# A change to a kernel

A Trainium2 kernel in raw Bass. Each change is traced through the code before it is run; then its result is given, and at the end why.

## The inputs

The reference program's inputs, by name, type and shape:

~~~text
L0_attn_u: float32 [4, 512, 128]
L0_attn_in_proj_w: float32 [560, 128]
L0_attn_conv_w: float32 [128, 1, 4]
L0_attn_conv_b: float32 [128]
L0_attn_out_proj_w: float32 [128, 144]
L0_attn_ln_g: float32 [128]
L0_attn_ln_b: float32 [128]
L0_attn_gn_g: float32 [128]
L0_attn_gn_b: float32 [128]
L0_attn_A_log: float32 [128, 16]
L0_attn_D: float32 [128]
L0_ffn_centroids: float32 [16, 128]
L0_ffn_expert_biases: float32 [16]
L0_ffn_Wr: float32 [16, 128, 128]
L0_ffn_br: float32 [16, 128]
L0_ffn_Ws: float32 [2, 128, 128]
L0_ffn_bs: float32 [2, 128]
~~~

## The kernel

This version passes the check below. Parts that the changes do not touch are left out, as marked.

~~~python
from contextlib import ExitStack
import numpy as np
import concourse.bass as bass
from concourse import mybir
F32 = mybir.dt.float32
BF16 = mybir.dt.bfloat16
ALU = mybir.AluOpType
ACT = mybir.ActivationFunctionType
AX = mybir.AxisListType.X
B, L, D = 4, 512, 128
DS, KW, GN = 16, 4, 8
E = 16
TT = L // 128
NI = D // DS
NG = D // NI
NQ = 4
SP3 = 3
RING = 2 * NQ
EPS = 1e-5
XP = L + KW - 1
C_ID, C_AVG, C_Y, C_S, C_B, C_G, C_END = np.cumsum([0, 128, 128, NQ * 32, 32, NQ * NI, E]).tolist()
W_DT, W_X, W_Z, W_SG, W_B, W_C, W_CEN, W_END = np.cumsum([0] + [D] * 6 + [E]).tolist()
O_RES, O_Y, O_S, O_END = np.cumsum([0] + [D] * 3).tolist()
(V_CW, V_CB, V_LG, V_LB, V_GG, V_GB, V_D, V_BS, V_A, V_EB, V_END) = np.cumsum(
    [0, KW, 1, 1, 1, 1, 1, 1, 2, NG, E]).tolist()
def mamba_moe(nc, x, xT, const, vec, w_in, w_out, w_r, w_s, b_r, out):
    with ExitStack() as ctx:
        def sb(name, shape, dt=F32):
            return ctx.enter_context(nc.sbuf_tensor(name, shape, dt))
        def pb(name):
            return ctx.enter_context(nc.psum_tensor(name, [128, L], F32))
        def sem(name):
            return ctx.enter_context(nc.semaphore(name))
# ... lines 34 to 52 left out
        def v(i, n=1):
            return vecs[:, i:i + n]
# ... lines 55 to 62 left out
        b_row = sb("b_row", [128, 2 * L])
        c_row = sb("c_row", [128, 2 * L])
        g_parts = sb("g_parts", [SP3 * E, 2 * L], BF16)
        g_ch = sb("g_ch", [E, 2 * L])
        dt_parts = sb("dt_parts", [SP3 * 32, NQ, 2 * L], BF16)
        u_parts = sb("u_parts", [SP3 * 32, NQ, 2 * L], BF16)
# ... lines 69 to 72 left out
        xh_tok = sb("xh_tok", [128, TT, D])
# ... lines 74 to 79 left out
        dt3 = sb("dt3", [128, SP3, L], BF16); u3 = sb("u3", [128, SP3, L], BF16)
# ... lines 81 to 117 left out
        S = {n: sem(n) for n in names}
        def cols(b):
            return bass.ts(b, L)
        def slot(b):
            return bass.ts(b % 2, L)
        def stepno(b, g):
            return b * NG + (g + 1)
        def isfirst(b):
            return isinstance(b, int) and b == 0
        def wait_apart(eng, *pairs):
            pairs = [(name, val if isinstance(val, int) else eng.compute_val(val)) for name, val in pairs]
            eng.wait_ge(S["set_dve"], 1)
            for name, val in pairs:
                eng.wait_ge(S[name], val)
        block = ctx.enter_context(nc.Block())
        @block.sync
        def _(eng):
            eng.dma_start(x_tok[:, 0:TT, :], x[0].rearrange("(t p) d -> p t d", p=128)).then_inc(S["x0_in"], 16)
            eng.dma_start(vecs[:, :], vec).then_inc(S["vec_in"], 16)
            eng.dma_start(cst[:, :], const).then_inc(S["cst_in"], 16)
            eng.dma_start(win[:, :], w_in).then_inc(S["win_in"], 16)
            eng.dma_start(ws[:, :, :], w_s).then_inc(S["ws_in"], 16)
            for b in range(1, B):
                eng.dma_start(x_tok[:, b * TT:(b + 1) * TT, :],
                              x[b].rearrange("(t p) d -> p t d", p=128)).then_inc(S["x_in"], 16)
            eng.dma_start(wr[:, :, :], w_r).then_inc(S["wr_in"], 16)
            eng.dma_start(br[:, :], b_r).then_inc(S["br_in"], 16)
            eng.dma_start(wout[:, :], w_out).then_inc(S["wout_in"], 16)
            eng.dma_start(x_ch[:, :], xT).then_inc(S["xch_in"], 16)
            def stack(n):
                for src, dst, lo, rdy in ((dt3, dt_parts, "dt_lo", "dt_parts_rdy"), (u3, u_parts, "u_lo", "u_parts_rdy")):
                    wait_apart(eng, (lo, n + 1))
                    for j in range(NQ):
                        for s in range(SP3):
                            eng.dma_start(dst[32 * s:32 * s + 32, j, slot(n)],
                                          src[32 * j:32 * j + 32, s, :]).then_inc(S[rdy], 16)
            def store(b):
                wait_apart(eng, ("o3_rdy", b + 1))
                eng.dma_start(out[:, cols(b)], o3[:, :]).then_inc(S["out_done"], 16)
            stack(0)
            stack(1)
# ... lines 159 to 162 left out
            store(B - 1)
            eng.wait_ge(S["out_done"], 16 * B)
        @block.vector
        def _(dve):
            def inc(ins, name):
                ins.then_inc(S[name], 1)
# ... lines 169 to 173 left out
            dve.tensor_tensor(bias_sh[:, :], v(V_BS), v(V_BS + 1), ALU.add).then_inc(S["set_dve"], 1)
            def ln1_a(n):
                if isfirst(n):
                    dve.wait_ge(S["x0_in"], 16)
                else:
                    dve.wait_ge(S["x_in"], 16 * (B - 1))
                for t in range(TT):
                    last = dve.bn_stats(st1[:, t, :], x_tok[:, n * TT + t, :])
                inc(last, "ln1_stats")
            def ln1_b(n):
                wait_apart(dve, ("ln1_stats", n + 1))
                for t in range(TT):
                    last = dve.bn_aggr(mv1[:, t, :], st1[:, t, :])
                inc(last, "ln1_mv")
            def ln1_c(n):
                dve.wait_ge(S["ln1_rstd"], n + 1)
                if not isfirst(n):
                    dve.wait_ge(S["pe_h"], n)
                for t in range(TT):
                    last = dve.tensor_scalar(xn_tok[:, t, :], x_tok[:, n * TT + t, :], mv1[:, t, 0:1], r1[:, t:t + 1],
                                             ALU.subtract, ALU.mult)
                inc(last, "xn_tok_rdy")
            def ln2_a(n):
                dve.wait_ge(S["xn_tok_rdy"], n + 1)
                for t in range(TT):
                    last = dve.bn_stats(st2[:, t, :], xn_tok[:, t, :])
                inc(last, "ln2_stats")
            def ln2_b(n):
                wait_apart(dve, ("ln2_stats", n + 1))
                for t in range(TT):
                    last = dve.bn_aggr(mv2[:, t, :], st2[:, t, :])
                inc(last, "ln2_mv")
            def ln2_c(n):
                dve.wait_ge(S["ln2_rstd"], n + 1)
                for t in range(TT):
                    last = dve.tensor_scalar(xh_tok[:, t, :], xn_tok[:, t, :], mv2[:, t, 0:1], r2[:, t:t + 1],
                                             ALU.subtract, ALU.mult)
                inc(last, "xh_tok_rdy")
            def bc_e(t2):
                return t2[:, :].unsqueeze(2).to_broadcast([128, TT, E])
            def rt1(n):
                dve.wait_ge(S["pe_score"], n + 1)
                inc(dve.tensor_tensor(sc[:, :, :], work[:, 0:TT * E].rearrange("p (t e) -> p t e", e=E),
                                      v(V_EB, E).unsqueeze(1).to_broadcast([128, TT, E]), ALU.add), "rt_sc")
            def rt2(n):
                dve.wait_ge(S["rt_sc"], n + 1)
                inc(dve.tensor_reduce(mx[:, :], sc[:, :, :], AX, ALU.max), "rt_mx")
            def rt3(n):
                dve.wait_ge(S["rt_mx"], n + 1)
                inc(dve.tensor_tensor(scm[:, :, :], sc[:, :, :], bc_e(mx), ALU.subtract), "rt_scm")
            def rt4(n):
                dve.wait_ge(S["rt_exp"], n + 1)
                inc(dve.tensor_reduce(sm[:, :], se[:, :, :], AX, ALU.add), "rt_sum")
            def rt5(n):
                dve.wait_ge(S["rt_sum"], n + 1)
                inc(dve.reciprocal(rs[:, :], sm[:, :]), "rt_rcp")
            def rt6(n):
                dve.wait_ge(S["rt_rcp"], n + 1)
                inc(dve.tensor_tensor(pr[:, :, :], se[:, :, :], bc_e(rs), ALU.mult), "rt_pr")
            def rt7(n):
                wait_apart(dve, ("rt_pr", n + 1))
                for t in range(TT):
                    last = dve.max(top8[:, t, :], pr[:, t, :])
                inc(last, "rt_top")
            def rt8(n):
                dve.wait_ge(S["rt_top"], n + 1)
                inc(dve.tensor_copy(top2[:, :, 0:2], top8[:, :, 0:2]), "rt_top2")
            def rt9(n):
                wait_apart(dve, ("rt_top2", n + 1))
                for t in range(TT):
                    last = dve.match_replace(rest[:, t, :], top2[:, t, :], pr[:, t, :], 0.0)
                inc(last, "rt_rest")
            def rt10(n):
                dve.wait_ge(S["rt_rest"], n + 1)
                if not isfirst(n):
                    dve.wait_ge(S["pe_gch"], n)
                inc(dve.tensor_tensor(gate[:, :, :], pr[:, :, :], rest[:, :, :], ALU.subtract), "rt_gate")
            def rt11(n):
                dve.wait_ge(S["rt_gate"], n + 1)
                inc(dve.tensor_copy(gate3[:, :, 0, :], gate[:, :, :]), "rt_hi")
            def rt12(n):
                dve.wait_ge(S["rt_hi"], n + 1)
                inc(dve.tensor_tensor(gres[:, :, :], gate[:, :, :], gate3[:, :, 0, :], ALU.subtract), "rt_res")
            def rt13(n):
                dve.wait_ge(S["rt_res"], n + 1)
                inc(dve.tensor_copy(gate3[:, :, 1, :], gres[:, :, :]), "rt_mid")
            def rt14(n):
                dve.wait_ge(S["rt_mid"], n + 1)
                inc(dve.tensor_tensor(gate3[:, :, 2, :], gres[:, :, :], gate3[:, :, 1, :], ALU.subtract), "rt_lo")
            def softplus(n):
                dve.wait_ge(S["sp_ln"], n + 1)
                if not isfirst(n):
                    dve.wait_ge(S["u_lo"], n)
                inc(dve.scalar_tensor_tensor(dtv[:, :], work[:, :], 0.0, sp[:, :], ALU.max, ALU.add), "dtv_rdy")
# ... lines 268 to 279 left out
            def inputs(b, g):
                dve.wait_ge(S["u_bc"], stepno(b, g))
                if g == 0:
                    dve.wait_ge(S["b_row_rdy"], b + 1)
                if not (isfirst(b) and g < 2):
                    dve.wait_ge(S["scan_done"], stepno(b, g) - 2)
                inc(dve.tensor_tensor(dbu[:, g % 2, :], u_ps[:, :], b_row[:, slot(b)], ALU.mult), "dbu_rdy")
            def scan(b, g):
                dve.wait_ge(S["da_rdy"], stepno(b, g))
                dve.wait_ge(S["dbu_rdy"], stepno(b, g))
                if not (isfirst(b) and g < RING):
                    dve.wait_ge(S["hc_rdy"], stepno(b, g) - RING)
                    dve.wait_ge(S["sums_done"], b * NQ + g // NQ - 1)
                inc(dve.tensor_tensor_scan(hs[:, g % RING, :], da_ps[g % 2][:, :], dbu[:, g % 2, :], 0.0,
                                           ALU.mult, ALU.add), "scan_done")
            def gated(b, e):
                dve.wait_ge(S["g_bc"], stepno(b, e))
                if not (isfirst(b) and e < 2):
                    dve.wait_ge(S["ffn_done"], stepno(b, e) - 2)
                inc(dve.tensor_tensor(xg[:, e % 2, :], g_ps[:, :], xn_ch[:, cols(b)], ALU.mult), "xg_rdy")
            def ffn_sum(b):
                dve.wait_ge(S["ffn_done"], stepno(b, E - 1))
                dve.wait_ge(S["set_dve"], 3)
                if not isfirst(b):
                    dve.wait_ge(S["gf_rdy"], b)
                inc(dve.scalar_tensor_tensor(fv[:, :], f_ps[:, :], bias_sh[:, :], xn_ch[:, cols(b)], ALU.add, ALU.add),
                    "fv_rdy")
            def y_sum(b):
                dve.wait_ge(S["sums_done"], NQ * b + NQ)
                dve.wait_ge(S["xc_rdy"], b + 1)
                if not isfirst(b):
                    dve.wait_ge(S["yn_rdy"], b)
                inc(dve.scalar_tensor_tensor(yv[:, :], xc[:, slot(b)], v(V_D), y_ps[:, :], ALU.mult, ALU.add), "yv_rdy")
            def s_sum(b):
                dve.wait_ge(S["sgs_rdy"], b + 1)
                if not isfirst(b):
                    dve.wait_ge(S["pe_out"], b)
                inc(dve.tensor_tensor(sv[:, :], s_ps[:, :], sgs[:, slot(b)], ALU.mult), "sv_rdy")
            def gn1(b):
                dve.wait_ge(S["yv_rdy"], b + 1)
                inc(dve.bn_stats(gst[:, :], yv[:, :]), "gn_stats")
            def gn2(b):
                wait_apart(dve, ("gn_stats", b + 1))
                inc(dve.bn_aggr(gmv[:, :], gst[:, :]), "gn_mv")
            def gn3(b):
                dve.wait_ge(S["pe_gmu"], b + 1)
                inc(dve.tensor_copy(gm[:, :], work[:, 0:2]), "gn_mu")
            def gn4(b):
                dve.wait_ge(S["gn_mu"], b + 1)
                inc(dve.tensor_tensor(dm[:, :], gmv[:, 0:1], gm[:, 0:1], ALU.subtract), "gn_dm")
                dve.wait_ge(S["gn_dm"], b + 1)
                inc(dve.tensor_tensor(dm2[:, :], dm[:, :], dm[:, :], ALU.mult), "gn_dm2")
            def gn5(b):
                dve.wait_ge(S["pe_gvar"], b + 1)
                inc(dve.tensor_tensor(gvar[:, :], work[:, 0:1], gm[:, 1:2], ALU.add), "gn_var")
            def gn6(b):
# ... lines 336 to 340 left out
                inc(dve.tensor_tensor(gc[:, :], v(V_GB), gma[:, :], ALU.subtract), "gn_c")
            def plus_u(b):
                dve.wait_ge(S["pe_out"], b + 1)
                if not isfirst(b):
                    dve.wait_ge(S["o2_rdy"], b)
                inc(dve.tensor_tensor(o1[:, :], work[:, :], xn_ch[:, cols(b)], ALU.add), "o1_rdy")
            def sequence(b, before, after):
                n = b + 1
                inputs(b, 0)
                for g in range(NG):
                    if g < NG - 1:
                        inputs(b, g + 1)
                    scan(b, g)
                    if before and g == 0:
                        ffn_sum(b - 1)
                    if before and g == 2:
                        y_sum(b - 1)
                        s_sum(b - 1)
                    gated(b, g)
                    if after:
                        if g == 0:
                            ln1_a(n)
                            ln1_b(n)
                        if g == 1:
                            ln1_c(n)
                            ln2_a(n)
                            ln2_b(n)
                        if g == 2:
                            ln2_c(n)
                        if g == 7:
                            softplus(n)
                        if g == 8:
                            conv(n, 0)
                            conv(n, 1)
                        if g == 9:
                            conv(n, 2)
                            conv(n, 3)
                            rt1(n)
                        if g == 10:
                            rt2(n)
                            rt3(n)
                        if g == 11:
                            rt4(n)
                            rt5(n)
                            rt6(n)
                        if g == 12:
                            rt7(n)
                            rt8(n)
                            rt9(n)
                            rt10(n)
                        if g == 13:
                            rt11(n)
                            rt12(n)
                            rt13(n)
                            rt14(n)
                    if before:
                        if g == 2:
                            gn1(b - 1)
                            gn2(b - 1)
                        if g == 4:
                            gn3(b - 1)
                            gn4(b - 1)
                        if g == 5:
                            gn5(b - 1)
                        if g == 6:
                            gn6(b - 1)
                        if g == 9 and not after:
                            plus_u(b - 1)
                        if g == 8 and after:
                            plus_u(b - 1)
            ln1_a(0)
            ln1_b(0)
            dve.wait_ge(S["cst_in"], 16)
# ... lines 414 to 420 left out
            dve.tensor_copy(sel_ex[:, :, :], cst[0:SP3 * E, C_G:C_G + E].unsqueeze(2).to_broadcast(
                [SP3 * E, E, 128])).then_inc(S["consts_ready"], 1)
            dve.wait_ge(S["ws_in"], 16)
            dve.tensor_tensor(wsum[:, :], ws[:, 0, :], ws[:, 1, :], ALU.add).then_inc(S["set_dve"], 1)
# ... lines 425 to 429 left out
                conv(0, k)
            for rt in (rt1, rt2, rt3, rt4, rt5, rt6, rt7, rt8, rt9, rt10, rt11, rt12, rt13, rt14):
                rt(0)
            sequence(0, False, True)
            with dve.Fori(1, B - 1) as b:
                sequence(b, True, True)
            sequence(B - 1, True, False)
# ... lines 437 to 440 left out
        def _(act):
            def go(name, dst, src, func, **kw):
                act.activation(dst, src, func, **kw).then_inc(S[name], 1)
            def sigmoid(part, n, names, t, src):
                if part == 0:
                    go(names[0], t, src, ACT.Exp, scale=-1.0)
# ... lines 447 to 452 left out
            def rstd(n, need, mid, done, var, t):
                act.wait_ge(S[need], n + 1)
                go(mid, t, var, ACT.Ln, bias=eps_t[:, :])
                act.wait_ge(S[mid], n + 1)
                go(done, t, t, ACT.Exp, scale=-0.5)
            def xn_out(n):
                act.wait_ge(S["pe_xn"], n + 1)
                act.activation(xn_now[:, :], work[:, :], ACT.Copy)
                go("xn_ch_rdy", xn_ch[:, cols(n)], work[:, :], ACT.Copy)
            def h_out(n):
                act.wait_ge(S["pe_h"], n + 1)
                go("h_ch_rdy", h_ch[:, cols(n)], work[:, :], ACT.Identity, scale=v(V_LG), bias=v(V_LB))
            def sp_1(n):
                act.wait_ge(S["pe_dt"], n + 1)
                go("sp_abs", sp[:, :], work[:, :], ACT.Abs)
            def sp_2(n):
                act.wait_ge(S["sp_abs"], n + 1)
                go("sp_exp", sp[:, :], sp[:, :], ACT.Exp, scale=-1.0)
            def sp_3(n):
                act.wait_ge(S["sp_exp"], n + 1)
                go("sp_ln", sp[:, :], sp[:, :], ACT.Ln, bias=one_t[:, :])
            def x_out(n):
                act.wait_ge(S["pe_x"], n + 1)
                act.wait_ge(S["set_dve"], 1)
                go("xpad_rdy", xpad[:, bass.ds(n * XP + KW - 1, L)], work[:, :], ACT.Copy)
            SX = ("sx_e", "sx_l", "sx_rdy")
            def sx(part, n):
                if part == 0:
                    act.wait_ge(S["cv_rdy"], n + 1)
                    if not isfirst(n):
                        act.wait_ge(S["xc_rdy"], n)
                sigmoid(part, n, SX, sxv, cv1[:, :] if part == 0 else sxv)
            def zl_out(n):
                act.wait_ge(S["pe_z"], n + 1)
                if not isfirst(n):
                    act.wait_ge(S["zs_rdy"], n)
                go("zl_rdy", zl[:, :], work[:, :], ACT.Copy)
            def szp(part, n):
                if part == 0:
                    act.wait_ge(S["zl_rdy"], n + 1)
                sigmoid(part, n, ("sz_e", "sz_l", "sz_rdy"), szv, zl[:, :] if part == 0 else szv)
            def sgp(part, n):
                if part == 0:
                    act.wait_ge(S["pe_sg"], n + 1)
                sigmoid(part, n, ("sg_e", "sg_l", "sgs_rdy"), sgv, work[:, :] if part == 0 else sgs[:, slot(n)])
            def sfp(part, b):
                if part == 0:
                    act.wait_ge(S["fv_rdy"], b + 1)
                    if not isfirst(b):
                        act.wait_ge(S["gf_rdy"], b)
                sigmoid(part, b, ("sf_e", "sf_l", "sf_rdy"), sfv, fv[:, :] if part == 0 else sfv)
            def row_out(n, pe, rdy, dst):
                act.wait_ge(S[pe], n + 1)
                go(rdy, dst[:, slot(n)], work[:, :], ACT.Copy)
# ... lines 507 to 514 left out
            def rt_exp(n):
                act.wait_ge(S["rt_scm"], n + 1)
                go("rt_exp", se[:, :, :], scm[:, :, :], ACT.Exp)
            def g_parts_out(n):
                act.wait_ge(S["pe_gparts"], n + 1)
                go("g_parts_rdy", g_parts[:, slot(n)], work_b[0:SP3 * E, 0:L], ACT.Copy)
            def g_ch_out(n):
                act.wait_ge(S["pe_gch"], n + 1)
                go("g_ch_rdy", g_ch[:, slot(n)], work[0:E, :], ACT.Copy)
            def decay(b, g):
                act.wait_ge(S["dt_bc"], stepno(b, g))
                go("da_rdy", da_ps[g % 2][:, :], da_ps[g % 2][:, :], ACT.Exp, scale=a_neg[:, g:g + 1])
            def gn_apply(b):
# ... lines 528 to 531 left out
                go("yn_rdy", yn[:, :], yv[:, :], ACT.Identity, scale=ga[:, :], bias=gc[:, :])
            def hi_dt(n):
                part_hi(n, "dtv_rdy", "dt_hi", dtv, dt3, "dt_parts_rdy")
            def hi_u(n):
                part_hi(n, "uv_rdy", "u_hi", uv, u3, "u_parts_rdy")
            def mid_dt(n):
                part_mid(n, "dt_res", "dt_mid", dtr, dt3)
            def mid_u(n):
                part_mid(n, "u_res", "u_mid", ur, u3)
            def ln_rstd(n, k):
                mv, r = ((mv1, r1), (mv2, r2))[k - 1]
                rstd(n, f"ln{k}_mv", f"ln{k}_log", f"ln{k}_rstd", mv[:, :, 1], r[:, :])
            def sequence(b, before, after):
                n = b + 1
                decay(b, 0)
                for g in range(NG):
                    if g < NG - 1:
                        decay(b, g + 1)
                    if after:
                        if g == 0:
                            ln_rstd(n, 1)
                        if g == 1:
                            ln_rstd(n, 2)
                        if g == 3:
                            xn_out(n)
                        if g == 4:
                            h_out(n)
                        if g == 6:
                            sp_1(n)
                            sp_2(n)
                            sp_3(n)
                        if g == 7:
                            x_out(n)
                            hi_dt(n)
                        if g == 8:
                            mid_dt(n)
                        if g == 9:
                            zl_out(n)
                        if g == 10:
                            sx(0, n)
                            sx(1, n)
                            rt_exp(n)
                            sx(2, n)
                        if g == 11:
                            szp(0, n)
                            szp(1, n)
                            szp(2, n)
                            sgp(0, n)
                            hi_u(n)
                            sgp(1, n)
                        if g == 12:
                            mid_u(n)
                            sgp(2, n)
                            row_out(n, "pe_b", "b_row_rdy", b_row)
                        if g == 13:
                            row_out(n, "pe_c", "c_row_rdy", c_row)
                        if g == 14:
                            g_parts_out(n)
                        if g == 15:
                            g_ch_out(n)
                    if before:
                        if g == 1:
                            sfp(0, b - 1)
                        if g == 2:
                            sfp(1, b - 1)
                            sfp(2, b - 1)
                        if g == 5:
                            rstd(b - 1, "gn_var", "gn_log", "gn_rstd", gvar[:, :], gr[:, :])
                        if g == 6:
                            gn_apply(b - 1)
            act.preload_act_table_set("natural_log_exp_and_others")
            act.wait_ge(S["vec_in"], 16)
            go("set_act", a_neg[:, :], v(V_A, NG), ACT.Exp)
            act.wait_ge(S["set_act"], 1)
# ... lines 606 to 632 left out
            g_parts_out(0)
            g_ch_out(0)
            act.wait_ge(S["set_act"], 2)
            sequence(0, False, True)
            with act.Fori(1, B - 1) as b:
                sequence(b, True, True)
            sequence(B - 1, True, False)
# ... lines 640 to 644 left out
        def _(pool):
            def tt(name, dst, a, b, op):
                pool.tensor_tensor(dst, a, b, op).then_inc(S[name], 1)
            def outputs(b, g):
                waits = [("scan_done", stepno(b, g))]
                if g == 0:
                    waits.append(("c_row_rdy", b + 1))
                if not (isfirst(b) and g < RING):
                    waits.append(("sums_done", b * NQ + g // NQ - 1))
                wait_apart(pool, *waits)
                tt("hc_rdy", hc[:, g % RING, :], hs[:, g % RING, :], c_row[:, slot(b)], ALU.mult)
            def dt_split(n, k):
                pool.wait_ge(S[("dt_hi", "dt_mid")[k]], n + 1)
                if k == 0:
                    tt("dt_res", dtr[:, :], dtv[:, :], dt3[:, 0, :], ALU.subtract)
                else:
                    tt("dt_lo", dt3[:, 2, :], dtr[:, :], dt3[:, 1, :], ALU.subtract)
            def u_split(n, k):
                pool.wait_ge(S[("u_hi", "u_mid")[k]], n + 1)
                if k == 0:
                    tt("u_res", ur[:, :], uv[:, :], u3[:, 0, :], ALU.subtract)
                else:
                    tt("u_lo", u3[:, 2, :], ur[:, :], u3[:, 1, :], ALU.subtract)
            def x_silu(n):
                wait_apart(pool, ("sx_rdy", n + 1), ("cv_rdy", n + 1))
                tt("xc_rdy", xc[:, slot(n)], cv1[:, :], sxv, ALU.mult)
            def x_dt(n):
                wait_apart(pool, ("xc_rdy", n + 1), ("dtv_rdy", n + 1))
                tt("uv_rdy", uv[:, :], dtv[:, :], xc[:, slot(n)], ALU.mult)
# ... lines 674 to 685 left out
            def times_g(b):
                pool.wait_ge(S["o1_rdy"], b + 1)
                pool.wait_ge(S["gf_rdy"], b + 1)
                tt("o2_rdy", o2[:, :], o1[:, :], gf[:, :], ALU.mult)
# ... lines 690 to 693 left out
            def sequence(b, before, after):
                n = b + 1
                for g in range(NG):
                    outputs(b, g)
                    if before:
                        if g == 3:
                            f_silu(b - 1)
                        if g == 7:
                            y_gate(b - 1)
                        if g == 10:
                            times_g(b - 1)
                        if g == 13:
                            plus_x(b - 1)
                    if after:
                        if g == 8:
                            dt_split(n, 0)
                        if g == 9:
                            dt_split(n, 1)
                        if g == 11:
                            x_silu(n)
                            x_dt(n)
                        if g == 12:
                            u_split(n, 0)
                            u_split(n, 1)
                        if g == 14:
                            z_silu(n)
            dt_split(0, 0)
            dt_split(0, 1)
# ... lines 722 to 735 left out
        def _(pe):
            def flip(n, src, rdy, after, done):
                pe.wait_ge(S[rdy], n + 1)
                after()
                for t in range(TT):
                    mm = pe.transpose(work[:, t * 128:(t + 1) * 128], src[:, t, :], ident)
                mm.then_inc(S[done], 1)
            def project(n, w, after, done):
                after()
                pe.matmul(work[:, :], win[:, w:w + D], h_ch[:, cols(n)], start=True, stop=True).then_inc(S[done], 1)
            def last(name, count):
                def wait():
                    pe.wait_ge(S[name], count)
                return wait
            def nothing():
                pass
            def scores(n, after):
                after()
                for t in range(TT):
                    mm = pe.matmul(work[:, t * E:(t + 1) * E], xn_now[:, t * 128:(t + 1) * 128],
                                   win[:, W_CEN:W_CEN + E], start=True, stop=True)
                mm.then_inc(S["pe_score"], 1)
            def gate_parts(n, after):
                wait_apart(pe, ("rt_lo", n + 1))
                after()
                for t in range(TT):
                    mm = pe.transpose(work_b[0:SP3 * E, t * 128:(t + 1) * 128],
                                      gate3[:, t, :, :].rearrange("p s e -> p (s e)"), ident_b[:, :])
                mm.then_inc(S["pe_gparts"], 1)
            def gate_flip(n, after):
                after()
                for t in range(TT):
                    mm = pe.transpose(work[0:E, t * 128:(t + 1) * 128], gate[:, t, :], ident)
                mm.then_inc(S["pe_gch"], 1)
            def spread_dt(b, g):
                if g == 0:
                    pe.wait_ge(S["dt_parts_rdy"], 16 * NQ * SP3 * (b + 1))
                if not (isfirst(b) and g < 2):
                    pe.wait_ge(S["scan_done"], stepno(b, g) - 2)
                q, j = divmod(g, NQ)
                pe.matmul(da_ps[g % 2][:, :], sel_ch[:, q, :, :].rearrange("p n i -> p (n i)"),
                          dt_parts[:, j, slot(b)], start=True, stop=True).then_inc(S["dt_bc"], 1)
            def spread_u(b, g):
                if g == 0:
                    pe.wait_ge(S["u_parts_rdy"], 16 * NQ * SP3 * (b + 1))
                if not (isfirst(b) and g < 1):
                    pe.wait_ge(S["dbu_rdy"], stepno(b, g) - 1)
                q, j = divmod(g, NQ)
                pe.matmul(u_ps[:, :], sel_ch[:, q, :, :].rearrange("p n i -> p (n i)"),
                          u_parts[:, j, slot(b)], start=True, stop=True).then_inc(S["u_bc"], 1)
            def spread_gate(b, e):
                wait_apart(pe, *([("g_parts_rdy", b + 1)] if e == 0 else []),
                           *([] if isfirst(b) and e < 1 else [("xg_rdy", stepno(b, e) - 1)]))
                pe.matmul(g_ps[:, :], sel_ex[:, e, :], g_parts[:, slot(b)], start=True, stop=True).then_inc(S["g_bc"], 1)
            def expert(b, e):
                pe.wait_ge(S["xg_rdy"], stepno(b, e))
                mm = pe.matmul(f_ps[:, :], wr[:, e, :], xg[:, e % 2, :], start=False, stop=(e == E - 1))
                mm.then_inc(S["ffn_done"], 1)
# ... lines 794 to 803 left out
            def sums(b, q):
                pe.wait_ge(S["hc_rdy"], b * NG + NQ * (q + 1))
                if q == 0 and not isfirst(b):
                    pe.wait_ge(S["sv_rdy"], b)
# ... lines 808 to 814 left out
                mm.then_inc(S["sums_done"], 1)
            def gn_mean(b, after):
                pe.wait_ge(S["gn_mv"], b + 1)
                after()
                pe.matmul(work[:, 0:2], g_avg, gmv[:, :], start=True, stop=True).then_inc(S["pe_gmu"], 1)
            def gn_spread(b, after):
                pe.wait_ge(S["gn_dm2"], b + 1)
                after()
                pe.matmul(work[:, 0:1], g_avg, dm2[:, :], start=True, stop=True).then_inc(S["pe_gvar"], 1)
            def project_out(b, after):
                after()
                if isfirst(b):
                    pe.wait_ge(S["wout_in"], 16)
                pe.matmul(work[:, :], wout[:, O_RES:O_RES + D], h_ch[:, cols(b)], start=True, stop=False)
                pe.wait_ge(S["sv_rdy"], b + 1)
                pe.matmul(work[:, :], wout[:, O_S:O_S + D], sv[:, :], start=False, stop=False)
                pe.wait_ge(S["yg_rdy"], b + 1)
                pe.matmul(work[:, :], wout[:, O_Y:O_Y + D], yg[:, :], start=False, stop=True).then_inc(S["pe_out"], 1)
            def sequence(b, before, after):
                n = b + 1
                spread_dt(b, 0)
                spread_u(b, 0)
                spread_dt(b, 1)
                spread_gate(b, 0)
                for g in range(NG):
                    if g < NG - 1:
                        spread_u(b, g + 1)
                    if g < NG - 2:
                        spread_dt(b, g + 2)
                    if before and g == 0:
                        expert(b - 1, E - 1)
                    if before and g == 1:
                        sums(b - 1, NQ - 1)
                    if g == 1:
                        shared(b)
                    if g >= 1:
                        expert(b, g - 1)
                    if g < NG - 1:
                        spread_gate(b, g + 1)
                    if g in (5, 9, 13):
                        sums(b, (g - 5) // 4)
                    if after and g == 3:
                        flip(n, xn_tok, "xn_tok_rdy", last("g_ch_rdy", n), "pe_xn")
                    if after and g == 4:
                        flip(n, xh_tok, "xh_tok_rdy", last("xn_ch_rdy", n + 1), "pe_h")
                    if before and g == 4:
                        gn_mean(b - 1, last("h_ch_rdy", n + 1) if after else last("g_ch_rdy", n))
                    if before and g == 5:
                        gn_spread(b - 1, last("gn_mu", b))
                    if after and g == 6:
                        project(n, W_DT, wait_dt(n, b, before), "pe_dt")
                    if after and g == 7:
                        project(n, W_X, last("dtv_rdy", n + 1), "pe_x")
                    if before and g == 8:
                        project_out(b - 1, last("xpad_rdy", n + 1) if after else last("gn_var", b))
                    if after and g == 9:
                        scores(n, last("o1_rdy", b) if before else last("xpad_rdy", n + 1))
                        project(n, W_Z, last("rt_sc", n + 1), "pe_z")
                    if after and g == 11:
                        project(n, W_SG, last("zl_rdy", n + 1), "pe_sg")
                    if after and g == 12:
                        project(n, W_B, last("sg_e", n + 1), "pe_b")
                    if after and g == 13:
                        project(n, W_C, last("b_row_rdy", n + 1), "pe_c")
                    if after and g == 14:
                        gate_parts(n, last("c_row_rdy", n + 1))
                    if after and g == 15:
                        gate_flip(n, last("g_parts_rdy", n + 1))
            def wait_dt(n, b, before):
                def wait():
                    pe.wait_ge(S["h_ch_rdy"], n + 1)
                    if before:
                        pe.wait_ge(S["gn_var"], b)
                return wait
            pe.wait_ge(S["cst_in"], 16)
            flip(0, xn_tok, "xn_tok_rdy", nothing, "pe_xn")
# ... lines 891 to 899 left out
            pe.wait_ge(S["consts_ready"], 2)
            gate_parts(0, last("sg_e", 1))
            gate_flip(0, last("g_parts_rdy", 1))
            sequence(0, False, True)
            with pe.Fori(1, B - 1) as b:
                sequence(b, True, True)
            sequence(B - 1, True, False)
# ... lines 907 to 911 left out
def kernel(**inputs):
# ... lines 913 to 931 left out
    parts = {name: w[:, lo:hi] for name, lo, hi in (
        ("x", 0, D), ("z", D, 2 * D), ("dt", 2 * D, 3 * D), ("res", 3 * D, 4 * D),
        ("b", 4 * D, 4 * D + DS), ("c", 4 * D + DS, 4 * D + 2 * DS), ("sg", 4 * D + 2 * DS, 4 * D + 3 * DS))}
# ... lines 935 to 954 left out
    args = [nc.dram_tensor(f"in_{k}", val.shape, mybir.dt.from_np(val.dtype), kind="ExternalInput").ap()
            for k, val in arrays.items()]
    args.append(nc.dram_tensor("out_ch", (D, B * L), F32, kind="ExternalOutput").ap())
# ... lines 958 to 961 left out
~~~

## The check

Each version is built for the chip and then run in the instruction-level simulator with its race detector on. The run must end, and the outputs must be finite and agree with the reference within bounds. A version can fail by a data race, a semaphore race, a deadlock, NaN or inf, wrong values, a read of memory that it has not written, or a refusal by the build. The simulator fills memory that was never written with NaN and refuses most reads of bytes that still belong to an earlier tile.

## Change 1, to the kernel above

~~~diff
--- before.py
+++ after.py
@@ -122,6 +122,8 @@
             return bass.ts(b % 2, L)
         def stepno(b, g):
             return b * NG + (g + 1)
+        def ahead(b, g, k):
+            return (b, g + k) if g + k < NG else (b + 1, g + k - NG)
         def isfirst(b):
             return isinstance(b, int) and b == 0
         def wait_apart(eng, *pairs):
@@ -145,10 +147,11 @@
             eng.dma_start(wout[:, :], w_out).then_inc(S["wout_in"], 16)
             eng.dma_start(x_ch[:, :], xT).then_inc(S["xch_in"], 16)
             def stack(n):
-                for src, dst, lo, rdy in ((dt3, dt_parts, "dt_lo", "dt_parts_rdy"), (u3, u_parts, "u_lo", "u_parts_rdy")):
-                    wait_apart(eng, (lo, n + 1))
-                    for j in range(NQ):
-                        for s in range(SP3):
+                for src, dst, rdy, parts in ((dt3, dt_parts, "dt_parts_rdy", ("dt_hi", "dt_mid", "dt_lo")),
+                                             (u3, u_parts, "u_parts_rdy", ("u_hi", "u_mid", "u_lo"))):
+                    for s, part in enumerate(parts):
+                        wait_apart(eng, (part, n + 1))
+                        for j in range(NQ):
                             eng.dma_start(dst[32 * s:32 * s + 32, j, slot(n)],
                                           src[32 * j:32 * j + 32, s, :]).then_inc(S[rdy], 16)
             def store(b):
@@ -346,68 +349,85 @@
                 inc(dve.tensor_tensor(o1[:, :], work[:, :], xn_ch[:, cols(b)], ALU.add), "o1_rdy")
             def sequence(b, before, after):
                 n = b + 1
-                inputs(b, 0)
                 for g in range(NG):
-                    if g < NG - 1:
-                        inputs(b, g + 1)
-                    scan(b, g)
-                    if before and g == 0:
-                        ffn_sum(b - 1)
-                    if before and g == 2:
-                        y_sum(b - 1)
-                        s_sum(b - 1)
-                    gated(b, g)
-                    if after:
+                    if g < NG - 1 or after:
+                        inputs(*ahead(b, g, 1))
+                    if before:
                         if g == 0:
-                            ln1_a(n)
-                            ln1_b(n)
-                        if g == 1:
-                            ln1_c(n)
-                            ln2_a(n)
-                            ln2_b(n)
-                        if g == 2:
-                            ln2_c(n)
-                        if g == 7:
-                            softplus(n)
-                        if g == 8:
-                            conv(n, 0)
-                            conv(n, 1)
-                        if g == 9:
-                            conv(n, 2)
-                            conv(n, 3)
-                            rt1(n)
-                        if g == 10:
-                            rt2(n)
-                            rt3(n)
-                        if g == 11:
-                            rt4(n)
-                            rt5(n)
-                            rt6(n)
-                        if g == 12:
-                            rt7(n)
-                            rt8(n)
-                            rt9(n)
-                            rt10(n)
-                        if g == 13:
-                            rt11(n)
-                            rt12(n)
-                            rt13(n)
-                            rt14(n)
-                    if before:
-                        if g == 2:
-                            gn1(b - 1)
+                            ffn_sum(b - 1)
+                        if g == 3:
                             gn2(b - 1)
                         if g == 4:
                             gn3(b - 1)
-                            gn4(b - 1)
                         if g == 5:
                             gn5(b - 1)
                         if g == 6:
                             gn6(b - 1)
-                        if g == 9 and not after:
+                    if after:
+                        if g == 1:
+                            ln1_b(n)
+                        if g == 2:
+                            ln2_a(n)
+                        if g == 6:
+                            softplus(n)
+                        if g == 8:
+                            rt1(n)
+                        if g == 9:
+                            rt4(n)
+                        if g == 10:
+                            rt7(n)
+                        if g == 11:
+                            rt10(n)
+                        if g == 12:
+                            rt13(n)
+                    scan(b, g)
+                    if before:
+                        if g == 2:
+                            y_sum(b - 1)
+                            s_sum(b - 1)
+                        if g == 4:
+                            gn4(b - 1)
+                        if g == 8:
                             plus_u(b - 1)
-                        if g == 8 and after:
-                            plus_u(b - 1)
+                    if after:
+                        if g == 0:
+                            ln1_a(n)
+                        if g == 2:
+                            ln2_b(n)
+                        if g == 6:
+                            conv(n, 0)
+                        if g == 7:
+                            conv(n, 2)
+                        if g == 8:
+                            rt2(n)
+                        if g == 9:
+                            rt5(n)
+                        if g == 10:
+                            rt8(n)
+                        if g == 11:
+                            rt11(n)
+                        if g == 12:
+                            rt14(n)
+                    gated(b, g)
+                    if before and g == 2:
+                        gn1(b - 1)
+                    if after:
+                        if g == 1:
+                            ln1_c(n)
+                        if g == 3:
+                            ln2_c(n)
+                        if g == 6:
+                            conv(n, 1)
+                        if g == 7:
+                            conv(n, 3)
+                        if g == 8:
+                            rt3(n)
+                        if g == 9:
+                            rt6(n)
+                        if g == 10:
+                            rt9(n)
+                        if g == 11:
+                            rt12(n)
             ln1_a(0)
             ln1_b(0)
             dve.wait_ge(S["cst_in"], 16)
@@ -430,6 +450,7 @@
                 conv(0, k)
             for rt in (rt1, rt2, rt3, rt4, rt5, rt6, rt7, rt8, rt9, rt10, rt11, rt12, rt13, rt14):
                 rt(0)
+            inputs(0, 0)
             sequence(0, False, True)
             with dve.Fori(1, B - 1) as b:
                 sequence(b, True, True)
@@ -543,62 +564,61 @@
                 rstd(n, f"ln{k}_mv", f"ln{k}_log", f"ln{k}_rstd", mv[:, :, 1], r[:, :])
             def sequence(b, before, after):
                 n = b + 1
-                decay(b, 0)
                 for g in range(NG):
-                    if g < NG - 1:
-                        decay(b, g + 1)
-                    if after:
-                        if g == 0:
-                            ln_rstd(n, 1)
-                        if g == 1:
-                            ln_rstd(n, 2)
-                        if g == 3:
-                            xn_out(n)
-                        if g == 4:
-                            h_out(n)
-                        if g == 6:
-                            sp_1(n)
-                            sp_2(n)
-                            sp_3(n)
-                        if g == 7:
-                            x_out(n)
-                            hi_dt(n)
-                        if g == 8:
-                            mid_dt(n)
-                        if g == 9:
-                            zl_out(n)
-                        if g == 10:
-                            sx(0, n)
-                            sx(1, n)
-                            rt_exp(n)
-                            sx(2, n)
-                        if g == 11:
-                            szp(0, n)
-                            szp(1, n)
-                            szp(2, n)
-                            sgp(0, n)
-                            hi_u(n)
-                            sgp(1, n)
-                        if g == 12:
-                            mid_u(n)
-                            sgp(2, n)
-                            row_out(n, "pe_b", "b_row_rdy", b_row)
-                        if g == 13:
-                            row_out(n, "pe_c", "c_row_rdy", c_row)
-                        if g == 14:
-                            g_parts_out(n)
-                        if g == 15:
-                            g_ch_out(n)
+                    if g < NG - 1 or after:
+                        decay(*ahead(b, g, 1))
                     if before:
                         if g == 1:
                             sfp(0, b - 1)
+                            sfp(1, b - 1)
                         if g == 2:
-                            sfp(1, b - 1)
                             sfp(2, b - 1)
                         if g == 5:
                             rstd(b - 1, "gn_var", "gn_log", "gn_rstd", gvar[:, :], gr[:, :])
                         if g == 6:
                             gn_apply(b - 1)
+                    if after:
+                        if g == 1:
+                            ln_rstd(n, 1)
+                        if g == 2:
+                            xn_out(n)
+                        if g == 3:
+                            ln_rstd(n, 2)
+                        if g == 4:
+                            h_out(n)
+                        if g == 5:
+                            sp_1(n)
+                            sp_2(n)
+                            sp_3(n)
+                        if g == 6:
+                            x_out(n)
+                            hi_dt(n)
+                        if g == 7:
+                            mid_dt(n)
+                        if g == 8:
+                            sx(0, n)
+                            sx(1, n)
+                            sx(2, n)
+                        if g == 9:
+                            rt_exp(n)
+                            zl_out(n)
+                            szp(0, n)
+                        if g == 10:
+                            hi_u(n)
+                            szp(1, n)
+                            sgp(0, n)
+                        if g == 11:
+                            mid_u(n)
+                            szp(2, n)
+                            sgp(1, n)
+                            row_out(n, "pe_b", "b_row_rdy", b_row)
+                        if g == 12:
+                            sgp(2, n)
+                            row_out(n, "pe_c", "c_row_rdy", c_row)
+                        if g == 13:
+                            g_parts_out(n)
+                        if g == 14:
+                            g_ch_out(n)
             act.preload_act_table_set("natural_log_exp_and_others")
             act.wait_ge(S["vec_in"], 16)
             go("set_act", a_neg[:, :], v(V_A, NG), ACT.Exp)
@@ -633,6 +653,7 @@
             g_parts_out(0)
             g_ch_out(0)
             act.wait_ge(S["set_act"], 2)
+            decay(0, 0)
             sequence(0, False, True)
             with act.Fori(1, B - 1) as b:
                 sequence(b, True, True)
@@ -700,22 +721,24 @@
                             f_silu(b - 1)
                         if g == 7:
                             y_gate(b - 1)
-                        if g == 10:
+                        if g == 11:
                             times_g(b - 1)
                         if g == 13:
                             plus_x(b - 1)
                     if after:
+                        if g == 6:
+                            dt_split(n, 0)
+                        if g == 7:
+                            dt_split(n, 1)
                         if g == 8:
-                            dt_split(n, 0)
+                            x_silu(n)
                         if g == 9:
-                            dt_split(n, 1)
+                            x_dt(n)
+                        if g == 10:
+                            u_split(n, 0)
                         if g == 11:
-                            x_silu(n)
-                            x_dt(n)
+                            u_split(n, 1)
                         if g == 12:
-                            u_split(n, 0)
-                            u_split(n, 1)
-                        if g == 14:
                             z_silu(n)
             dt_split(0, 0)
             dt_split(0, 1)
@@ -832,15 +855,9 @@
                 pe.matmul(work[:, :], wout[:, O_Y:O_Y + D], yg[:, :], start=False, stop=True).then_inc(S["pe_out"], 1)
             def sequence(b, before, after):
                 n = b + 1
-                spread_dt(b, 0)
-                spread_u(b, 0)
-                spread_dt(b, 1)
-                spread_gate(b, 0)
                 for g in range(NG):
-                    if g < NG - 1:
-                        spread_u(b, g + 1)
-                    if g < NG - 2:
-                        spread_dt(b, g + 2)
+                    if g < NG - 2 or after:
+                        spread_u(*ahead(b, g, 2))
                     if before and g == 0:
                         expert(b - 1, E - 1)
                     if before and g == 1:
@@ -849,36 +866,39 @@
                         shared(b)
                     if g >= 1:
                         expert(b, g - 1)
-                    if g < NG - 1:
-                        spread_gate(b, g + 1)
+                    if g < NG - 2 or after:
+                        spread_dt(*ahead(b, g, 2))
+                    if g < NG - 1 or after:
+                        spread_gate(*ahead(b, g, 1))
                     if g in (5, 9, 13):
                         sums(b, (g - 5) // 4)
-                    if after and g == 3:
+                    if after and g == 2:
                         flip(n, xn_tok, "xn_tok_rdy", last("g_ch_rdy", n), "pe_xn")
+                    if before and g == 3:
+                        gn_mean(b - 1, last("xn_ch_rdy", n + 1) if after else last("g_ch_rdy", n))
                     if after and g == 4:
-                        flip(n, xh_tok, "xh_tok_rdy", last("xn_ch_rdy", n + 1), "pe_h")
+                        flip(n, xh_tok, "xh_tok_rdy", last("gn_mu", b) if before else last("xn_ch_rdy", n + 1), "pe_h")
                     if before and g == 4:
-                        gn_mean(b - 1, last("h_ch_rdy", n + 1) if after else last("g_ch_rdy", n))
-                    if before and g == 5:
-                        gn_spread(b - 1, last("gn_mu", b))
+                        gn_spread(b - 1, last("h_ch_rdy", n + 1) if after else last("gn_mu", b))
+                    if after and g == 5:
+                        project(n, W_DT, wait_dt(n, b, before), "pe_dt")
                     if after and g == 6:
-                        project(n, W_DT, wait_dt(n, b, before), "pe_dt")
+                        project(n, W_X, last("dtv_rdy", n + 1), "pe_x")
                     if after and g == 7:
-                        project(n, W_X, last("dtv_rdy", n + 1), "pe_x")
+                        scores(n, last("xpad_rdy", n + 1))
                     if before and g == 8:
-                        project_out(b - 1, last("xpad_rdy", n + 1) if after else last("gn_var", b))
+                        project_out(b - 1, last("rt_sc", n + 1) if after else last("gn_var", b))
                     if after and g == 9:
-                        scores(n, last("o1_rdy", b) if before else last("xpad_rdy", n + 1))
-                        project(n, W_Z, last("rt_sc", n + 1), "pe_z")
+                        project(n, W_Z, last("o1_rdy", b) if before else last("rt_sc", n + 1), "pe_z")
+                    if after and g == 10:
+                        project(n, W_SG, last("zl_rdy", n + 1), "pe_sg")
                     if after and g == 11:
-                        project(n, W_SG, last("zl_rdy", n + 1), "pe_sg")
+                        project(n, W_B, last("sg_e", n + 1), "pe_b")
                     if after and g == 12:
-                        project(n, W_B, last("sg_e", n + 1), "pe_b")
+                        project(n, W_C, last("b_row_rdy", n + 1), "pe_c")
                     if after and g == 13:
-                        project(n, W_C, last("b_row_rdy", n + 1), "pe_c")
+                        gate_parts(n, last("c_row_rdy", n + 1))
                     if after and g == 14:
-                        gate_parts(n, last("c_row_rdy", n + 1))
-                    if after and g == 15:
                         gate_flip(n, last("g_parts_rdy", n + 1))
             def wait_dt(n, b, before):
                 def wait():
@@ -900,6 +920,11 @@
             pe.wait_ge(S["consts_ready"], 2)
             gate_parts(0, last("sg_e", 1))
             gate_flip(0, last("g_parts_rdy", 1))
+            spread_dt(0, 0)
+            spread_u(0, 0)
+            spread_gate(0, 0)
+            spread_dt(0, 1)
+            spread_u(0, 1)
             sequence(0, False, True)
             with pe.Fori(1, B - 1) as b:
                 sequence(b, True, True)
~~~

### Trace

1. The diff, hunk by hunk.
- `ahead(b, g, k)`: a new index helper that carries past NG into b+1.
- sync `stack`: waits per part (`dt_hi`, `dt_mid`, `dt_lo`, and the same for u) and swaps the loops. Touches `dt3`, `u3`, `dt_parts`, `u_parts`, `*_parts_rdy`.
- DVE `sequence`: `inputs` runs one step ahead across b. The ln, softplus, conv, rt, gn and `plus_u` calls are spread before `scan`, between `scan` and `gated`, and after `gated`. `inputs(0, 0)` moves to the preamble.
- ACT `sequence`: `decay` runs ahead, the other calls move about a step earlier, and `decay(0, 0)` is hoisted.
- Pool: `times_g` moves to g=11; the dt, x, u and z calls move earlier.
- PE `sequence`: the four leading spreads are removed. `spread_u` and `spread_dt` run two ahead and `spread_gate` one ahead. The `work` chain is re-ordered, and five spreads enter the preamble.

2. `stack`. Is each part written before its DMA? The code itself makes `dt_split` wait for `dt_hi` and then `dt_mid` before reading `dt3[:, 0, :]` and `dt3[:, 1, :]`, and `tt("dt_lo", dt3[:, 2, :], ...)` writes part 2. The DMA count stays 3*4 = 12, so `16 * NQ * SP3 * (b + 1)` still means a full stack. Overwriting `dt_parts` slot n%2 follows `dt_hi`, which descends from `dtv_rdy` and `pe_dt`. PE issued `pe_dt` after the spreads of b-2, and the Trainium skill says matmuls complete in program order. `part_hi` is partly left out; its wait on `*_parts_rdy` is not judged.

3. The PE preamble. `spread_dt(0, 0)`, `spread_u(0, 0)` and `spread_gate(0, 0)` need no scan. `spread_u(0, 1)` waits `dbu_rdy` >= stepno(0,1)-1 = 1, which the hoisted `inputs(0, 0)` supplies once `u_bc` is 1 and `b_row_rdy` is 1. `decay(0, 0)` needs `dt_bc` 1. All are supplied.

4. Steady hand-off at trip g. PE `spread_u(b, g+2)` waits `dbu_rdy` for g+1, issued at the top of DVE trip g. `spread_dt(b, g+2)` waits scan g. `spread_gate(b, g+1)` waits `xg_rdy` for `gated(b, g)`. DVE `inputs(g+1)` needs `u_bc` g+1, from PE trip g-1. At g=15, `inputs(b+1, 0)` waits `u_bc` 16(b+1)+1 from PE trip 14 and scan 14. In the last sequence the guards stop u and dt at 15. The indices agree.

5. The order on `work`, for b=1, n=2: `pe_xn` → `xn_ch_rdy` → `gn_mean` → `gn_mu` → xh flip → `h_ch_rdy` → `gn_spread` → `gn_var` → W_DT → `dtv_rdy` → W_X → `xpad_rdy` → scores → `rt_sc` → `project_out` → `o1_rdy` → W_Z → `zl_rdy` → W_SG → `sg_e` → W_B → `b_row_rdy` → W_C → `c_row_rdy` → gate parts → gate flip. Each write waits for the preceding reader, so the bank is not overlapped.

6. Every DVE wait placed between `scan(b, g)` and `gated(b, g)` now matters, because PE trip g issues `spread_gate(b, g+1)` before its `work` job, and that spread needs `gated(b, g)`. Can such a wait depend on the `work` job of the same PE trip? `gn4` at g=4 waits only `gn_mu`, made earlier on DVE. `y_sum` and `s_sum` at g=2 need `sums(b-1, 3)` from PE trip 1 and earlier results. `ln2_b`, `rt2`, `rt5`, `rt8`, `rt11` and `rt14` wait on DVE's own results. Two candidates remain: `conv(n, 0)` at g=6 and `plus_u(b - 1)` at g=8.

7. `plus_u` at g=8, with b=1. The DVE order is `inputs(1, 9)`, `rt1(2)`, `scan(1, 8)`, `plus_u(0)`, `rt2(2)`, `gated(1, 8)`. `plus_u(0)` begins `dve.wait_ge(S["pe_out"], b + 1)`, that is `pe_out` >= 1. The only printed increment is the final matmul of `project_out`, and its first call is `project_out(0)` in sequence 1 at g=8.
PE trip 8 in order: `spread_u(1, 10)`, `expert(1, 7)`, `spread_dt(1, 10)`, `spread_gate(1, 9)`, then `project_out(0, ...)`. `spread_gate(1, 9)` waits `("xg_rdy", stepno(b, e) - 1)` = 26-1 = 25. `xg_rdy` is raised only by `gated`, and count 25 is `gated(1, 8)`, which stands behind `plus_u(0)` on DVE.

8. Does anything break that ring? DVE waits for `pe_out` 1; PE stands at `xg_rdy` 25 before issuing the job that raises it. Both waits sit in their engine's own instruction stream, and no other engine raises either semaphore. In the version before, `gated(b, g)` preceded `plus_u(b - 1)` in the trip, so 25 arrived first. The change moved it ahead of `gated`, closing the cycle on every schedule.

9. `conv(n, 0)` at g=6 has the same shape earlier, in sequence 0. It sits between `scan(0, 6)` and `gated(0, 6)`. PE trip 6 issues `spread_gate(0, 7)`, waiting `xg_rdy` >= 7 = `gated(0, 6)`, and only then `project(n, W_X, ...)`, which leads through `pe_x` and `x_out` to `xpad_rdy`. If conv waits for `xpad_rdy`, the kernel stops there already. The body of `conv` is left out, so the verdict rests on step 7.

10. Remaining places. Pool: `y_gate(b-1)` at g=7 and `dt_split` at g=6 and 7 need ACT results of trips 6 and 7. The chain `x_silu` 8, `x_dt` 9, `u_split` 10 and 11 matches ACT `sx` 8, `hi_u` 10, `mid_u` 11. `times_g` at g=11 follows `plus_u` at g=8. ACT `decay(b, g+1)` uses `dt_bc` from PE trip g-1. None of these adds a cycle in the printed lines; `y_gate`, `f_silu` and `z_silu` are left out.

11. Weighing. The ring in step 7 is certain and built wholly from printed lines; the conv ring in step 9 may be met sooner and is the same kind of failure. No race or bad read was found that comes before. The forecast is that the kernel stops with DVE and PE waiting on each other, at the latest in sequence 1, step 8.

Verdict before the run: it deadlocks (chance of passing: 3 in 100).

### Result

The version deadlocked.

~~~text
DeadlockException: Deadlock detected!
simulate(): machine quiescent with 21 timeline(s) still parked — deadlock:
  Core 0: PE waits for DVE, DVE waits for ACT, ACT waits for PE.
  The program has branches, so an instruction said to be still to come may never run.
  Core 0: PE is stuck at I-2281 (Matmult, kernel.py:812): xg_rdy (Sem196) is 6 and must be >= 7. DVE I-492 (TensorTensor, kernel.py:302) would add 1, but comes 2 instructions after I-489, where DVE is stuck; 41 more instructions would add to it.
  Core 0: DVE is stuck at I-489 (TensorScalarPtr, kernel.py:275): xpad_rdy (Sem154) is 1 and must be >= 2. ACT I-1443 (Activation, kernel.py:464) would add 1, but comes 1 instruction after I-1442, where ACT is stuck; 1 more instruction would add to it.
~~~

## Trying a fix

Step 9 found this ring: DVE, likely in `conv(1, 0)`, needs `xpad_rdy` 2 while PE needs `xg_rdy` 7 from `gated(0, 6)`, and ACT waits for PE. Step 7 found the same slip in `plus_u`. Both calls belong after `gated`.

~~~diff
--- before.py
+++ after.py
@@ -388,6 +388,4 @@
                         if g == 4:
                             gn4(b - 1)
-                        if g == 8:
-                            plus_u(b - 1)
                     if after:
                         if g == 0:
@@ -395,6 +393,4 @@
                         if g == 2:
                             ln2_b(n)
-                        if g == 6:
-                            conv(n, 0)
                         if g == 7:
                             conv(n, 2)
@@ -412,4 +408,6 @@
                     if before and g == 2:
                         gn1(b - 1)
+                    if before and g == 8:
+                        plus_u(b - 1)
                     if after:
                         if g == 1:
@@ -418,4 +416,5 @@
                             ln2_c(n)
                         if g == 6:
+                            conv(n, 0)
                             conv(n, 1)
                         if g == 7:
~~~

With `gated(b, 6)` and `gated(b, 8)` issued first, PE passes `spread_gate` and reaches W_X and `project_out`, so `xpad_rdy` and `pe_out` can arrive. The order of the `work` readers is kept. The remaining risk is a left-out wait in `conv(n, 2)`, or a scratch buffer whose reader the earlier ACT and Pool calls overtake. The printed waits show no further ring, so a pass is more likely than not. Chance of passing: 77 in 100.

The patched version passed the check.

The run confirms that issuing `gated` before `conv(n, 0)` and `plus_u(b - 1)` removes the deadlock; it was not made on a chip. The patch cures the fault. It gives up only the place of these two calls ahead of `gated` in their trip and keeps the rest of the change. No run tested the `plus_u` hunk alone. That the stuck line 275 lies in `conv(1, 0)` was marked likely, since the body of `conv` is left out. The message bears it out: line 275 falls in the left-out lines, DVE waits for `xpad_rdy` 2 with `gated(0, 6)` next to raise `xg_rdy`, and `conv(n, 0)` is the only call between `scan` and `gated` at g=6.

## Why change 1 failed

The rule comes from the code and the message: each engine's stream waits in order, so a wait must not stand ahead of the increment that its raiser needs. Before the change, `gated(b, g)` came ahead of every `conv` call and of `plus_u` in its trip. The Trainium skill ("Debugging Trainium Hangs") lists unsatisfiable semaphore waits as a cause of kernel hangs, so the kernel would be expected to hang on a chip too; it was not run there.

The trace in hindsight. The forecast of a deadlock was right, though step 11 names only DVE and PE, and the ring that was met also runs through ACT. Step 9 traced the ring that was met; its doubt, "If conv waits for `xpad_rdy`", rested on the left-out `conv` and is settled by the message. The verdict itself leaned on step 7, a second ring whose count holds but which the run never reached; the patched version does not have it.

Step 6, "Two candidates remain", passes over `conv(n, 2)` at g=7, which also stood between `scan` and `gated` with its body left out. The patched version leaves it there and passes, so it closes no ring. Step 6 also passes over `ln1_a(n)` at g=0, which waits only for the x DMA, and its "waits only `gn_mu`" omits the wait of `gn4` on its own `gn_dm`; neither adds a ring. Step 1's claim that the other ACT calls "move about a step earlier" is false for `ln_rstd`, which moves later, from g=0 to 1 and from g=1 to 3, and for calls such as `h_out` and `zl_out`, which keep their trips. Step 2, "the spreads of b-2", is exact only if b stands for the stacked batch n; in the notation of `sequence` the earlier user of slot n%2 is n-2, which is b-1. Step 10 leaves `y_gate`, `f_silu` and `z_silu` unread, as it says.

To carry over. When work is moved ahead of an increment inside a software-pipelined loop, take each wait now standing before that increment and trace its raiser back through the other engines, checking that none of them must first wait for the same increment.
